# A change to a kernel

A Trainium2 kernel in Tile. Each change is traced through the code before it is run; then its result is given, and at the end why.

## The inputs

The reference program's inputs, by name, type and shape:

~~~text
x: float32 [4, 512, 512]
ctx_2048: float32 [4, 1024, 512]
mask_BxS2_bk0: bool [4, 1024]
g_xattn: float32 [2]
g_ffn: float32 [2]
L0_ffn_router_w: float32 [8, 512]
L0_ffn_wg: float32 [8, 512, 512]
L0_ffn_wu: float32 [8, 512, 512]
L0_ffn_wd: float32 [8, 512, 512]
L1_xattn_Wq: float32 [512, 512]
L1_xattn_bq: float32 [512]
L1_xattn_Wk: float32 [512, 512]
L1_xattn_bk: float32 [512]
L1_xattn_Wv: float32 [512, 512]
L1_xattn_bv: float32 [512]
L1_xattn_Wo: float32 [512, 512]
L1_xattn_bo: float32 [512]
L1_ffn_w1: float32 [8, 512, 2048]
L1_ffn_b1: float32 [8, 2048]
L1_ffn_w2: float32 [8, 2048, 512]
L1_ffn_b2: float32 [8, 512]
~~~

## The kernel

This version passes the check below. Parts that the changes do not touch are left out, as marked.

~~~python
from contextlib import ExitStack
import concourse.bass as bass
import concourse.tile as tile
from concourse import mybir
from concourse.masks import make_identity
from concourse._compat import with_exitstack
FP = mybir.dt.float32
BF = mybir.dt.bfloat16
F8 = mybir.dt.float8e4
U8 = mybir.dt.uint8
U32 = mybir.dt.uint32
AF = mybir.ActivationFunctionType
ALU = mybir.AluOpType
AX = mybir.AxisListType
PSUM = bass.MemoryType.PSUM
P = 128
# ... lines 17 to 47 left out
):
    nc = tc.nc
    B, S, D = x.shape
    M = mem.shape[1]
    E = wgT.shape[0]
    F = w1.shape[2]
    NT = S // P
    NK = D // P
    NM = M // P
    NF = F // P
    NH = 16
    HD = D // NH
    CAP = S // E
    HALF = 512
    def pool(stack, name, bufs=1, side=None, space=None):
        kw = {"name": name, "bufs": bufs}
        if side is not None:
            kw["side"] = side
        if space is not None:
            kw["space"] = space
        return stack.enter_context(tc.tile_pool(**kw))
# ... lines 69 to 72 left out
    ident_bf = const.tile([P, P], BF, tag="ident_bf", name="ident_bf")
# ... lines 74 to 79 left out
    for e in range(E):
        nc.gpsimd.memset(iota_e[:, e : e + 1], float(e))
    xs = []
    for b in range(B):
# ... lines 84 to 107 left out
    def ln_part(b, j, tag):
        if j == 0:
            mv_of[b] = stat.tile([P, NT, 2], FP, tag="mv", name=f"mv_{tag}_{b}", bufs=6)
        bn = stat.tile([P, 6], FP, tag="bn", name=f"bn_{tag}_{b}_{j}")
# ... lines 112 to 136 left out
    def ln_stats(b, tag, eng):
        mv = mv_of.pop(b)
        return mv[:, :, 0], rsqrt(mv[:, :, 1], NT, f"{tag}_{b}", eng)
# ... lines 140 to 149 left out
    NQ = B * NT
# ... lines 151 to 160 left out
    oh_all = sortp.tile([P, NQ, E], BF, tag="oh_all", name="oh_all")
# ... lines 162 to 166 left out
    earlier = sortp.tile([P, P], BF, tag="earlier", name="earlier")
# ... lines 168 to 172 left out
    ones_b = sortp.tile([P, P], BF, tag="ones_b", name="ones_b")
    nc.gpsimd.memset(ones_b, 1.0)
    room_e = sortp.tile([P, E], FP, tag="room_e", name="room_e")
    for e in range(E):
        nc.gpsimd.memset(room_e[:, e : e + 1], float(e * ROOM))
# ... lines 178 to 199 left out
    def place_of(n):
        return (n // NT + 1) % B, n % NT
    back_of = {}
    def fetch_row(back, b, j):
        t = ((b - 1) % B) * NT + j
# ... lines 205 to 209 left out
    def add_row(b, j, eng):
        xt = xs[b][:, j, :]
        eng.tensor_tensor(xt, xt, back_of.pop((b, j)), ALU.add)
# ... lines 213 to 221 left out
    memc = pool(late_stack, "memc")
# ... lines 223 to 226 left out
    def ln_tile(n, tag):
        b, j = place_of(n)
        bn = sst.tile([P, 6], FP, tag="bn", name=f"bn_{tag}_{n}")
        nc.vector.bn_stats(bn, xs[b][:, j, :])
        mv = sst.tile([P, 2], FP, tag="mv1", name=f"mv_{tag}_{n}")
        nc.vector.bn_aggr(mv, bn)
        ve = sst.tile([P, 1], FP, tag="ve1", name=f"ve_{tag}_{n}")
        nc.vector.tensor_scalar(ve, mv[:, 1:2], LN_EPS, None, ALU.add)
        lv = sst.tile([P, 1], FP, tag="lv1", name=f"lv_{tag}_{n}")
        nc.scalar.activation(lv, mv[:, 1:2], AF.Ln, bias=eps_t)
        r0 = sst.tile([P, 1], FP, tag="r01", name=f"r0_{tag}_{n}")
        nc.scalar.activation(r0, lv, AF.Exp, scale=-0.5)
        q0 = sst.tile([P, 1], FP, tag="q01", name=f"q0_{tag}_{n}")
        nc.vector.tensor_scalar(q0, r0, r0, ve, ALU.mult, ALU.mult)
        q1 = sst.tile([P, 1], FP, tag="q11", name=f"q1_{tag}_{n}")
        nc.vector.tensor_scalar(q1, q0, -0.5, 1.5, ALU.mult, ALU.add)
        rstd = sst.tile([P, 1], FP, tag=f"rs1{tag}", name=f"rstd_{tag}_{n}", bufs=4)
        nc.vector.tensor_scalar(rstd, q1, r0, None, ALU.mult)
        return mv, rstd
    def normalise_tile(dst, n, mv, rstd):
        b, j = place_of(n)
# ... lines 248 to 250 left out
    with ExitStack() as st:
        rawp = pool(st, "raw")
        wk = pool(st, "a_work", bufs=2)
        ps_s = pool(st, "a_ps_s", bufs=1, space=PSUM)
        ps_p = pool(st, "a_ps_p", bufs=2, space=PSUM)
        ps_1 = pool(st, "a_ps_1", bufs=1, space=PSUM)
        st.enter_context(
            tc.manual_schedule(engines={ET.PE, ET.Activation, ET.DVE, ET.Pool, ET.SP})
        )
        scale0 = 1.0 / float(D) ** 0.5
        mem_of, raw_of, asum_of, xn_of, xnT_of, pr_of, prT_of, s_of = (
# ... lines 262 to 265 left out
        def load_x(p):
            b = place_of(p * NT)[0]
            nc.sync.dma_start(out=xs[b], in_=x[b].rearrange("(t p) d -> p t d", p=P))
        def load_memT(p):
            b = place_of(p * NT)[0]
# ... lines 271 to 277 left out
        def load_first():
            b = place_of(0)[0]
# ... lines 280 to 284 left out
            t = memp.tile([P, NK, M], FP, tag="memT", name=f"memT_{b}", bufs=1)
            m = memp.tile([P, NM, D], FP, tag="mem", name=f"mem_{b}")
            nc.sync.dma_start(out=xs[b][:, 0, :], in_=x_0[:, 0, :])
            for h in range(M // HALF):
                for k in range(0, NK, 2):
                    nc.sync.dma_start(
                        out=t[:, k : k + 2, bass.ts(h, HALF)],
                        in_=memT_0[:, k : k + 2, bass.ts(h, HALF)],
# ... lines 293 to 300 left out
        def load_mem(p):
            b = place_of(p * NT)[0]
# ... lines 303 to 315 left out
        def set_valid(p):
# ... lines 317 to 320 left out
            else:
                junk = rawp.tile([P, NK * D], BF, tag="junk", name=f"junk_mk_{p}", bufs=1)
# ... lines 323 to 339 left out
        def weight_sum(q):
            asum = sst.tile([P, 1], FP, tag="asum", name=f"asum_{q}")
            junk = rawp.tile([P, NK * D], BF, tag="junk", name=f"junk_{q}", bufs=1)
            nc.scalar.activation(junk, raw_of[q], AF.Abs, accum_out=asum)
            asum_of[q] = asum
        def weight_scale(q):
            e, k = divmod(q, 3)
            tot = ps_1.tile([P, 512], FP, tag="tot", name=f"tot_{q}")
            nc.tensor.matmul(
                tot[:, 0:1], lhsT=ones, rhs=asum_of.pop(q), start=True, stop=True
# ... lines 350 to 359 left out
        def weight_store(q):
            e, k = divmod(q, 3)
            t = rawp.tile([P, NK * D], F8, tag="tern", name=f"t_{q}", bufs=3)
            nc.scalar.activation(t, raw_of.pop(q), AF.Copy, bias=-MAGIC, saturate=False)
# ... lines 364 to 371 left out
        def turn_x(n):
            xn = xn_of.pop(n)
            tp = ps_1.tile([P, NK, P], FP, tag="tpx", name=f"a_tp_{n}")
            for k in range(NK):
                nc.tensor.transpose(tp[:, k, :], xn[:, bass.ts(k, P)], ident)
            xnT = wk.tile([P, NK, P], FP, tag="xnT", name=f"a_xnT_{n}")
            nc.scalar.copy(xnT, tp)
            xnT_of[n] = xnT
        def scores(n):
            xnT, memT_t = xnT_of.pop(n), mem_of[n // NT][0]
            s_ps = ps_s.tile([P, M], FP, tag="s", name=f"a_s_{n}")
            for h in range(M // HALF):
                for k in range(NK):
                    nc.tensor.matmul(
                        s_ps[:, bass.ts(h, HALF)], lhsT=xnT[:, k, :],
                        rhs=memT_t[:, k, bass.ts(h, HALF)],
                        start=(k == 0), stop=(k == NK - 1),
                    )
            s_of[n] = s_ps
        def softmax(n):
# ... lines 392 to 394 left out
            nc.vector.tensor_tensor_reduce(
                out=pr, in0=s_of.pop(n), in1=bias, scale=scale0, scalar=-3.0e38,
# ... lines 397 to 403 left out
        def turn_p(n):
            pr = pr_of[n][0]
            prT = wk.tile([P, NM, P], FP, tag="prT", name=f"a_prT_{n}")
            for h in range(NM // 4):
                tp = ps_p.tile([P, 4, P], FP, tag="tp", name=f"a_tp2_{n}_{h}")
                for c in range(4):
                    nc.tensor.transpose(tp[:, c, :], pr[:, bass.ts(h * 4 + c, P)], ident)
                nc.scalar.copy(prT[:, bass.ts(h, 4), :], tp)
            prT_of[n] = prT
        def readout(n, between=None):
            prT, mem_t = prT_of.pop(n), mem_of[n // NT][1]
            o_ps = ps_1.tile([P, D], FP, tag="o", name=f"a_o_{n}")
            for c in range(NM):
# ... lines 417 to 420 left out
                if between is not None:
                    between(c)
            return o_ps
        def finish(n, o_ps):
            b, j = place_of(n)
            rr = sst.tile([P, 1], FP, tag="rr", name=f"a_rr_{n}")
            nc.vector.reciprocal(rr, pr_of.pop(n)[1])
# ... lines 428 to 432 left out
        def early_keys(ps, h, ks=range(NK)):
            for k in ks:
                nc.tensor.matmul(
                    ps[:, bass.ts(h, HALF)], lhsT=proj["k"][:, k, 0:P],
                    rhs=mem_of[B - 1][0][:, k, bass.ts(h, HALF)],
# ... lines 438 to 447 left out
        def route_2(n):
            xn, am = route_of[n]
            tp = ps_1.tile([P, NK, P], FP, tag="tpx", name=f"b_tp_{n}")
            for k in range(NK):
                nc.tensor.transpose(tp[:, k, :], xn[:, bass.ts(k, P)], ident)
            xnT = wk.tile([P, NK, P], FP, tag="bxnT", name=f"b_xnT_{n}", bufs=1)
            nc.scalar.copy(xnT, tp)
# ... lines 455 to 462 left out
            nc.vector.tensor_scalar(
                row[:, 0 : 2 * D].bitcast(BF), xn, -MAGIC, 127.0, ALU.add, ALU.min
# ... lines 465 to 488 left out
        def route_4(n):
# ... lines 490 to 504 left out
            else:
                total = sst.tile([P, E], BF, tag="oh_sum", name=f"b_ohsum_{n}")
# ... lines 507 to 520 left out
            row = route_of.pop(n)[1]
# ... lines 522 to 537 left out
        def warm(n, count):
            tot = ps_1.tile([P, 512], FP, tag="tot", name=f"tot_pe_{n}")
            for i in range(count):
                nc.tensor.matmul(
                    tot, lhsT=idle[:, 0:P], rhs=idle, start=(i == 0), stop=(i == count - 1)
                )
        idle = rawp.tile([P, 512], BF, tag="idle", name="idle_pe", bufs=1)
# ... lines 545 to 607 left out
        k0_ps = ps_s.tile([P, M], FP, tag="s", name="c_k_0")
# ... lines 609 to 616 left out
        v_all = memp.tile([P, NM, D], FP, tag="memT", name="c_v", bufs=1)
        acc_all = memp.tile([P, 4, 2, S], FP, tag="mem", name="c_acc")
        nc.scalar.activation(kT_all[:, 0, :], k0_ps, AF.Identity, bias=bk_t[:, 0:1])
    wk_t, wv_t, wq_t, wo_t = (proj[k] for k in "kvqo")
    memT_of = {0: mem_of[B - 1][0]}
    with ExitStack() as st:
        wk = pool(st, "b_work", bufs=2)
        wt_p = pool(st, "b_wt", bufs=3)
        ps_1 = pool(st, "b_ps_1", bufs=1, space=PSUM)
        ps_g = pool(st, "b_ps_g", bufs=2, space=PSUM)
        st.enter_context(
            tc.manual_schedule(engines={ET.PE, ET.Activation, ET.DVE, ET.Pool, ET.SP})
        )
        def small(shape, tag, dt=FP):
            return sortp.tile(shape, dt, tag=tag, name=f"b_{tag}")
        def per_tile(v):
            return v.unsqueeze(1).to_broadcast([P, NS, v.shape[-1]])
        def keys_0(o, n, ps, ks=range(NK)):
            for k in ks:
                nc.tensor.matmul(
                    ps, lhsT=wk_t[:, k, bass.ts(o, P)],
                    rhs=memT_of[0][:, k, bass.ts(n, HALF)],
                    start=(k == 0), stop=(k == NK - 1),
                )
            if k == NK - 1:
                nc.scalar.activation(
                    kT_all[:, o, bass.ts(n, HALF)], ps, AF.Identity, bias=bk_t[:, o : o + 1]
                )
        def values_0(c, ps, ks=range(NK)):
# ... lines 646 to 716 left out
        nc.vector.tensor_scalar(widx, expert, float(P), lane, ALU.mult, ALU.add)
# ... lines 718 to 738 left out
        def turn(src, tag, i, copy):
            tp = ps_1.tile([P, NK, P], BF, tag=f"t{tag[0]}", name=f"b_tp_{tag}_{i}")
            for k in range(NK):
                nc.tensor.transpose(tp[:, k, :], src[:, bass.ts(k, P)], ident_bf)
            dst = wk.tile([P, NK, P], BF, tag=tag, name=f"b_{tag}_{i}")
            copy(dst, tp)
            return dst
        def up(i):
            xT, w = xT_of.pop(i), wt_of[i]
            gu = []
            for m in range(2):
                ps = ps_g.tile([P, D], FP, tag=f"g{m}", name=f"b_g{m}_{i}")
# ... lines 751 to 768 left out
        def gate(i):
            r = h_of[i]
            h = wk.tile([P, D], FP, tag="h", name=f"b_h_{i}", bufs=3)
            nc.vector.tensor_tensor(h, gu_of.pop(i)[1], r, ALU.mult)
            hm = sst.tile([P, 1], FP, tag="hm", name=f"b_hm_{i}")
            nc.vector.tensor_reduce(hm, h, AX.X, ALU.max, apply_absolute_value=True)
            c1 = c_of.pop(i)
# ... lines 776 to 787 left out
        def whole_2(i):
            h, _ = h_of.pop(i)
            hi = wk.tile([P, D], BF, tag="hi", name=f"b_hi_{i}", bufs=3)
            nc.vector.tensor_scalar(hi, h, -MAGIC, 127.0, ALU.add, ALU.min)
            hi_of[i] = hi
        def down(i, hT, tag="y"):
# ... lines 794 to 796 left out
            w = wt_of.pop(i)
# ... lines 798 to 803 left out
        def store_y(i):
            y = wk.tile([P, D], FP, tag="y", name=f"b_ys_{i}", bufs=3)
            nc.scalar.activation(y, y_of.pop(i), AF.Copy, scale=cg_of.pop(i))
# ... lines 807 to 819 left out
            nc.vector.tensor_tensor(picked, ohs, per_tile(wsc[:, k]), ALU.mult)
            nc.vector.tensor_reduce(ws_all[:, k, :], picked, AX.X, ALU.add)
        mine = small([P, NQ, E], "mine")
        nc.vector.tensor_tensor(
            mine, oh_all, off.unsqueeze(1).to_broadcast([P, NQ, E]), ALU.mult
        )
        posf = small([P, NQ], "posf")
        nc.vector.tensor_reduce(posf, mine, AX.X, ALU.add)
        nc.vector.tensor_tensor(pos, posf, rank_all, ALU.add)
        terms_at = [0, 1, 2] + [i for i in range(4, NS) if i % 3]
        for i in range(-1, NS):
            if 3 <= i + 3 < NS:
                fetch(i + 3)
                fetch_w(i + 3)
            hT = None
            if 0 <= i - 3 < NS:
                hT = turn(hi_of.pop(i - 3), "hT", i - 3, nc.vector.tensor_copy)
            if 0 <= i - 4 < NS:
                store_y(i - 4)
            if 0 <= i - 2 < NS:
                whole_1(i - 2)
                whole_2(i - 2)
            if 0 <= i < NS:
                up(i)
                scales(i)
                square(i)
            if i + 1 < NS:
                row = row_of[i + 1][:, 0 : 2 * D].bitcast(BF)
                xT_of[i + 1] = turn(row, "xT", i + 1, nc.scalar.copy)
                if i == -1:
                    keys_0(1, 1, k_1b, range(2, NK))
            if i in terms_at:
                some_terms(terms_at.index(i))
            if hT is not None:
                down(i - 3, hT)
            if 0 <= i < NS:
                gate(i)
        i = NS - 1
        whole_1(i - 1)
        hT = turn(hi_of.pop(i - 2), "hT", i - 2, nc.scalar.copy)
        store_y(i - 3)
        k_2a = bank("g0", "k_2a")
        keys_0(2, 0, k_2a, range(0, 1))
        down(i - 2, hT)
        keys_0(2, 0, k_2a, range(1, 2))
        whole_1(i)
        whole_2(i - 1)
        whole_2(i)
        store_y(i - 2)
        hT = [
            turn(hi_of.pop(i - 1), "hT", i - 1, nc.vector.tensor_copy),
            turn(hi_of.pop(i), "xT", i, nc.vector.tensor_copy),
        ]
        down(i - 1, hT[0], "g1")
        down(i, hT[1], "g0")
        store_y(i - 1)
        store_y(i)
        keys_0(2, 0, k_2a, range(2, NK))
        keys_0(2, 1, bank("g1", "k_2b"))
        for j in range(NT):
            fetch_row(acc_all[:, j, 1, :], 0, j)
        def normal_0(j):
            mv, r0 = row_stats.pop(j)
            rstd = newton(mv[:, 1:2], r0, 1, f"c_{j}", nc.vector)
            nmr = stat.tile([P, 1], FP, tag="nmr1", name=f"nmr_r_{j}")
            nc.vector.tensor_scalar(nmr, mv[:, 0:1], rstd, -1.0, ALU.mult, ALU.mult)
            nc.scalar.activation(
                acc_all[:, j, 0, :], xs[0][:, j, :], AF.Identity, bias=nmr, scale=rstd
            )
        row_0(0)
        values_0(1, bank("y", "vp_1"))
        row_0(1)
        normal_0(0)
        values_0(2, bank("g0", "vp_2"))
        row_0(2)
        normal_0(1)
        row_0(3)
        normal_0(2)
        normal_0(3)
    sort_stack.close()
# ... lines 900 to 914 stand in the diff
        ET = mybir.EngineType
        st.enter_context(
            tc.manual_schedule(engines={ET.PE, ET.Activation, ET.DVE, ET.Pool})
        )
        NG = B * NK
        U = 16
        AHEAD = 21
        LAG = 4
        T0 = NG * U - AHEAD + 1
        R0 = T0 - 15
        ones_bf = big.tile([P, P], BF, tag="ones_bf", name="c_ones_bf")
        nc.gpsimd.memset(ones_bf, 1.0)
        pieces = []
        for i in range(2):
            t = big.tile([P, NT, 4, HD], BF, tag=f"pc{i}", name=f"c_pc_{i}")
            nc.gpsimd.memset(t, 0.0)
            pieces.append(t)
        kT_of = {g: kT_all[:, g % NK, :] for g in range(NG)}
        qT_of, oT_of = {}, {}
        mxn_of, mT_of, e_of, acc_of, ou_of, rec_of = {}, {}, {}, {}, {}, {}
        rstd_of, xn_of, xnT_of = {}, {}, {}
        o_bank = ps_o.tile([P, S], FP, tag="o", name="c_o")
        def load_memory(b):
            t = memc.tile([P, NK, M], FP, tag="memT", name=f"c_memT_{b}", bufs=1)
            nc.sync.dma_start(out=t, in_=memT[b].rearrange("(k p) m -> p k m", p=P))
            memT_of[b] = t
        def normal_act(tag, b, j):
            xn = wk.tile([P, D], FP, tag="xn", name=f"{tag}_xn_{b}_{j}")
            rstd, nmr = rstd_of[tag, b]
            nc.scalar.activation(
                xn, xs[b][:, j, :], AF.Identity, bias=nmr[:, j : j + 1],
                scale=rstd[:, j : j + 1],
            )
            return xn
        def row_scales(tag, b):
            mean, rstd = ln_stats(b, tag, nc.gpsimd)
            nmr = stat.tile([P, NT], FP, tag=f"nmr{tag}", name=f"nmr_{tag}_{b}", bufs=B - 1)
            nc.gpsimd.tensor_tensor(nmr, mean, rstd, ALU.mult)
            nc.gpsimd.tensor_scalar(nmr, nmr, -1.0, None, ALU.mult)
            rstd_of[tag, b] = rstd, nmr
        def normalise_q(b, j):
            if j == 0:
                xnT_of[b] = [
                    big.tile([P, 2, S], FP, tag="e", name=f"c_xnT_{b}_{i}", bufs=EB)
                    for i in range(2)
                ]
# ... lines 961 to 967 stand in the diff
                evacuate(i // by_act, xnT_of[b][i][:, :, bass.ts(j, P)], tp[:, 2 * i : 2 * i + 2, :])
# ... lines 969 to 975 stand in the diff
                        start=(k == 0), stop=(k == NK - 1),
                    )
                qT = big.tile([P, S], FP, tag="qT", name=f"c_qT_{b}_{o}", bufs=6)
                nc.vector.tensor_scalar(
                    qT, ps, bq_t[:, o : o + 1], scale1, ALU.add, ALU.mult
                )
                qT_of[b * NK + o] = qT
        open_of = {}
        def part(h):
            return range(NK) if h is None else range(2 * h, 2 * h + 2)
# ... lines 986 to 992 stand in the diff
                    ps, lhsT=wk_t[:, k, bass.ts(o, P)],
                    rhs=memT_of[b][:, k, bass.ts(n, HALF)],
                    start=(k == 0), stop=(k == NK - 1),
                )
            if h == 0:
                return
            del open_of["k", g, n]
            nc.scalar.activation(
                kT_of[g][:, bass.ts(n, HALF)], ps, AF.Identity, bias=bk_t[:, o : o + 1]
            )
# ... lines 1003 to 1009 stand in the diff
                nc.tensor.matmul(
                    ps, lhsT=memT_of[b][:, k, bass.ts(c, P)], rhs=wv_t[:, k, :],
                    start=(k == 0), stop=(k == NK - 1),
                )
            if h == 0:
                return
            del open_of["v", b, c]
# ... lines 1017 to 1023 stand in the diff
                        start=(o == 0), stop=(o == NK - 1),
                    )
                y = wk.tile([P, D], FP, tag="xn", name=f"c_y_{b}_{j}")
# ... lines 1027 to 1032 stand in the diff
            if t >= 0 and t < NG * U:
                g, k = divmod(t, U)
                c, p = divmod(k, 2)
                todo_t = (2 * p, 2 * p + 1) if t < T0 else range(4)
            u = t + AHEAD
            if u < NG * U:
                gs, ks = divmod(u, U)
                jn, ph = divmod(ks, 2)
                j, n = divmod(jn, 2)
                if ks == 0:
                    mxn_of[gs] = stat.tile(
# ... lines 1044 to 1063 stand in the diff
                    s_of[i], lhsT=qT_of[gs][r, bass.ts(j, P)],
                    rhs=kT_of[gs][r, bass.ts(n, HALF)], start=True, stop=True,
                )
            for i in todo_t:
                r = slice(i * HD, (i + 1) * HD)
                nc.tensor.matmul(
                    t_of[i], lhsT=kT_of[g][r, bass.ts(c, P)], rhs=qT_of[g][r, :],
                    start=False, stop=True,
                )
            for m, i in enumerate(todo_t):
                if m % 2 == 0:
                    e_of[t + m // 2] = e_t = big.tile(
                        [P, 2, S], FP, tag="e", name=f"c_e_{t + m // 2}", bufs=EB
                    )
                nc.scalar.activation(e_t[:, i % 2, :], t_of[i], AF.Exp)
            for i in todo_s:
# ... lines 1080 to 1085 stand in the diff
            nc.vector.tensor_reduce(mm, mxn, AX.X, ALU.max)
            nm = stat.tile([P, NT, 4], FP, tag="cnm", name=f"c_nm_{g}")
            nc.gpsimd.tensor_scalar(nm, mm, -1.0, None, ALU.mult)
            for i in range(3):
                nc.gpsimd.tensor_copy(pc[:, :, :, i], nm)
# ... lines 1091 to 1097 stand in the diff
                )
            mT = wk.tile([P, S], BF, tag="mT", name=f"c_mT_{g}")
            nc.scalar.copy(mT, tp.rearrange("p j q -> p (j q)"))
            mT_of[g] = mT
        def weigh(g, c, h):
            b, o = divmod(g, NK)
            hs = bass.ts(h, S // 2)
            for i in range(4):
                nc.tensor.matmul(
                    o_bank[i * HD : (i + 1) * HD, hs],
                    lhsT=v_all[:, c, bass.ts(o * 4 + i, HD)],
                    rhs=e_of[g * U + 2 * c + i // 2][:, i % 2, hs],
                    start=(c == 0 and h == 0), stop=(c == NM - 1 and h == 1),
                )
            if c == NM - 1 and h == 1:
                ou_of[g] = wk.tile([P, S], FP, tag="ou", name=f"c_ou_{g}", bufs=1)
                nc.scalar.copy(ou_of[g], o_bank)
        one_chain = [g for g in range(2, NG - 2) if g not in (3, 7, 11)]
        chains = []
        def add_chunks(t):
            g, k = divmod(t, U)
            c, p = divmod(k, 2)
            if c == 0 or (g == NG - 1 and c >= NM - 2):
                return
            if c == 4 and (g not in one_chain or p == 0):
                return
            eng = nc.vector if t >= T0 else nc.gpsimd
            h = 1 if g in one_chain else c // 4
            if c == 1 or c == 5 and g not in one_chain:
                turn = chains.count(p) % 2
                chains.append(p)
                acc = acc_all[:, 2 * turn + p]
                acc_of[g, h, p] = acc
                eng.tensor_tensor(acc, e_of[t - 2], e_of[t], ALU.add)
            else:
# ... lines 1133 to 1139 stand in the diff
                    (e_of[g * U + 2 * c], e_of[g * U + 2 * c + 1]) for c in (NM - 2, NM - 1)
                ]
            for n, term in enumerate(terms):
                for i in range(4):
                    nc.tensor.matmul(
                        ps[i * HD : (i + 1) * HD, :], lhsT=ones[:, 0:HD],
                        rhs=term[i // 2][:, i % 2, :],
                        start=(n == 0), stop=(n == len(terms) - 1),
                    )
            if h == 1 and g == NG - 1:
                return ps
            if h == 0 or g in one_chain:
                rec_of[g] = wk.tile([P, S], FP, tag="rec", name=f"c_rec_{g}", bufs=1)
                nc.scalar.copy(rec_of[g], ps)
            else:
                nc.vector.tensor_tensor(rec_of[g], rec_of[g], ps, ALU.add)
        def divide(g, q):
            rq = rec_of[g][:, bass.ts(q, P)]
            nc.vector.reciprocal(rq, rq)
            if q == NT - 1:
                oT = big.tile([P, S], FP, tag="oT", name=f"c_oT_{g}", bufs=5)
                eng = nc.vector if g == NG - 2 else nc.gpsimd
                eng.tensor_tensor(oT, ou_of.pop(g), rec_of[g], ALU.mult)
                oT_of[g] = oT
        out_of, tp_of = {}, {}
        def reuse_memory():
            t = memc.tile([P, 2, NK, D], FP, tag="memT", name="c_wo_d_w", bufs=1)
            nc.sync.dma_start(out=t[:, 0], in_=WoT.rearrange("(k p) o -> p k o", p=P))
            nc.sync.dma_start(
                out=t[:, 1], in_=w1[0, :, 0:D].rearrange("(k p) f -> p k f", p=P)
            )
            xt = w3p.tile([P, NK, B, S], FP, tag="w3", name="d_xnT")
            return t[:, 0], t[:, 1], xt
        def normal_d(b, j, mean, rstd):
            xn = wk.tile([P, D], FP, tag="xn", name=f"d_xn_{b}_{j}")
            nc.vector.tensor_scalar(
                xn, xs[b][:, j, :], mean, rstd, ALU.subtract, ALU.mult
# ... lines 1177 to 1183 stand in the diff
                return tp
            leave_d(tp, b, j, eng)
        def leave_d(tp, b, j, eng):
            dst = d_xnT[:, :, b, bass.ts(j, P)]
            if eng is nc.scalar:
                nc.scalar.copy(dst, tp)
            else:
                nc.vector.tensor_copy(dst, tp)
        def ln_last(j):
            bn = stat.tile([P, 6], FP, tag="bn", name=f"bn_e_{j}")
            nc.vector.bn_stats(bn, xs[B - 1][:, j, :])
            mv = stat.tile([P, 2], FP, tag="mv1", name=f"mv_e_{j}", bufs=4)
# ... lines 1196 to 1202 stand in the diff
                    start=(o == 0), stop=False,
                )
            out_of[j] = ps
        def out_end(j):
            nc.tensor.matmul(
                out_of[j], lhsT=oT_of[NG - 1][:, bass.ts(j, P)], rhs=wo_last[:, NK - 1, :],
                start=False, stop=True,
            )
            xt = xs[B - 1][:, j, :]
            nc.vector.scalar_tensor_tensor(
                xt, out_of.pop(j), gate_x1, xt, ALU.mult, ALU.add
            )
        def divide_last(j, ps):
            q = bass.ts(j, P)
            g = NG - 1
            if j == 0:
                oT_of[g] = big.tile([P, S], FP, tag="oT", name=f"c_oT_{g}", bufs=5)
            rq = rec_of[g][:, q]
            nc.vector.tensor_tensor(rq, rq, ps[:, q], ALU.add)
            nc.vector.reciprocal(rq, rq)
            nc.vector.tensor_tensor(oT_of[g][:, q], ou_of[g][:, q], rq, ALU.mult)
        LEAD = AHEAD + 2
        early = {}
        for i, (f, args) in enumerate(
            [(project_v, (0, c)) for c in (6, 7)] + [(project_k, (3, n)) for n in range(2)]
        ):
            for h in range(2):
                if (i, h) != (0, 0):
                    early[4 * i + 2 * h - AHEAD + 1] = (f, args, h)
        stats_at = {89: ("c", 2), 121: ("d", 0), 153: ("c", 3), 185: ("d", 1), 217: ("d", 2)}
        xnT_of[0] = [
            big.tile([P, 2, S], FP, tag="e", name=f"c_xnT_0_{i}", bufs=EB) for i in range(2)
        ]
        for j in range(NT):
            xn_of[0, j] = acc_all[:, j, 0, :]
            turn_q(0, j, 2 if j < NT - 1 else 1)
# ... lines 1239 to 1244 stand in the diff
                    b = d // (NK * U)
                    normalise_q(b, j)
                d = t + LEAD + NT - j
                if d % (NK * U) == 0 and 1 <= d // (NK * U) < B:
                    turn_q(d // (NK * U), j)
            if (t + LEAD) % U == 0 and 0 <= t + LEAD < NG * U:
                g = (t + LEAD) // U
                if g >= NK:
                    for q in range(NT):
                        divide((t - 24) // U, q)
                    if t // U in one_chain:
                        acc = acc_of[t // U, 1, 0]
                        nc.vector.tensor_tensor(acc, acc, e_of[t - 1], ALU.add)
                if t in stats_at:
                    tag, b = stats_at[t]
                    for j in range(NT):
                        ln_part(b, j, tag)
                if g % NK == 0:
                    project_q(g // NK)
                if g >= NK:
                    project_k(g, 0)
                    project_k(g, 1)
            d = t - R0
            if 2 <= d < 14:
                leave_d(
                    tp_of.pop(d - 2), *divmod(d - 2, NT), (nc.vector, nc.scalar)[d % 2]
                )
            if 0 <= d < 12:
                b, j = divmod(d, NT)
                xn_of[b, j] = normal_act("d", b, j)
            if t >= -AHEAD and (t < T0 or t % 2 == 0):
                score_pairs(t)
            if t - 1 in stats_at:
                tag, b = stats_at[t - 1]
                row_scales(tag, b)
            if t in early:
                f, args, h = early[t]
                f(*args, h)
            for b, w, d in [(1, 4, t + LEAD)] + [(b, 8, t + 84 - b * NK * U) for b in (2, 3)]:
                if 0 <= d < 4 * w and d % w == 0:
                    back = (
                        acc_all[:, d // w, 0, :] if b == 1 else
                        wk.tile([P, D], FP, tag="xn", name=f"b_back_{b}_{d}")
                    )
                    fetch_row(back, b, d // w)
                if 0 <= d < 4 * w and d % w == w // 2 + 1:
                    add_row(b, d // w, nc.gpsimd)
                if b == 1 and w < d < 5 * w and d % w == 1:
                    ln_part(b, d // w - 1, "c")
                if b == 1 and d == 4 * w + 3:
                    row_scales("c", b)
            if (t + 6) % U == 0 and 0 <= (t + 6) // U < NG:
                split_maxima((t + 6) // U)
            if 0 <= t < NG * U:
                add_chunks(t)
            if (t + 2) % U == 0 and 0 <= (t + 2) // U < NG:
                turn_maxima((t + 2) // U)
            if 0 <= t - LAG < NG * U:
                g, k = divmod(t - LAG, U)
                if k == 0 and g % NK == 0 and g:
                    for c in range(NM):
                        project_v(g // NK, c)
                if t < T0:
                    weigh(g, k // 2, k % 2)
                elif t % 2 == 0:
                    weigh(g, k // 2, 0)
                    weigh(g, k // 2, 1)
            d = t - R0 - 1
            if 0 <= d < 12:
                b, j = divmod(d, NT)
                tp_of[d] = turn_d(ps_s, "s", b, j, xn_of.pop((b, j)), None)
            d = t - 2 * LAG
            if 0 <= d < NG * U - 1 and (d % U == 15 or d % U == 7 and d // U not in one_chain):
                sum_chunks(d // U, d % U // 8)
            if (t + LEAD) % (NK * U) == (NK - 1) * U and 0 <= t:
                b = (t + LEAD) // (NK * U) + 1
                if b < B:
                    load_memory(b)
            d = t - 24
            if d >= 0 and d % U < NT and d // U in (0, NG - 3, NG - 2):
                divide(d // U, d % U)
            d = t - 29
            if 0 <= d < (NG - 1) * U and d % (NK * U) == (NK - 1) * U:
                project_out(d // (NK * U))
            if t == NG * U - 38:
                wo_last, w1_first, d_xnT = reuse_memory()
            if t == NG * U - 49:
                nc.vector.tensor_scalar(bo_t, bo_t, gate_x1, None, ALU.mult)
            d = t - (NG * U - 48)
            if 0 <= d < 4 * NT and d % 4 == 0:
                xt = xs[B - 1][:, d // 4, :]
                nc.gpsimd.tensor_tensor(xt, xt, bo_t, ALU.add)
        out_begin(0)
        ps = sum_chunks(NG - 1, 1)
# ... lines 1339 to 1342 left out
        xn = normal_d(B - 1, 0, *ln_last(0))
# ... lines 1344 to 1348 left out
        turn_d(ps_s, "s", B - 1, 0, xn, nc.scalar)
# ... lines 1350 to 1352 left out
    with ExitStack() as st:
        wp = pool(st, "d_w", bufs=8)
        wk = pool(st, "d_work", bufs=2)
        ps_t = pool(st, "d_ps_t", bufs=2, space=PSUM)
        ps_h = pool(st, "d_ps_h", bufs=3, space=PSUM)
        ps_o = pool(st, "d_ps_o", bufs=2, space=PSUM)
# ... lines 1359 to 1361 left out
        for j in range(1, NT):
            xn = normal_d(B - 1, j, *ln_last(j))
            turn_d(ps_t, "tp", B - 1, j, xn, (nc.vector, nc.scalar)[j % 2])
        for e in range(E):
            w1c, w2c = [], []
            for n in range(NW):
# ... lines 1368 to 1370 left out
                t = wp.tile([P, NK, FW], FP, tag="w", name=f"d_w1_{e}_{n}")
# ... lines 1372 to 1375 left out
            for n in range(NW):
                t = wp.tile([P, NF // NW, D], FP, tag="w", name=f"d_w2_{e}_{n}")
# ... lines 1378 to 1383 left out
            hT = wk.tile([P, NF, B * CAP], FP, tag="hT", name=f"d_hT_{e}")
            for f in range(NF):
                ps = ps_h.tile([P, 512], FP, tag="h", name=f"d_h_{e}_{f}")
                n, fo = divmod(f, NF // NW)
                for k in range(NK):
                    nc.tensor.matmul(
                        ps[:, 0 : B * CAP],
# ... lines 1391 to 1394 left out
                nc.scalar.activation(
                    hT[:, f, :], ps[:, 0 : B * CAP], AF.Gelu, bias=b1_t[:, e, f : f + 1]
# ... lines 1397 to 1399 left out
            rows = slice(r0, r0 + CAP)
            for half in range(B * CAP // P):
                last = e == E - 1 and half == B * CAP // P - 1
                for o in ((slice(0, D // 2), slice(D // 2, D)) if last else (slice(0, D),)):
                    ps = ps_o.tile([P, D], FP, tag="o", name=f"d_o_{e}_{half}_{o.start}")
# ... lines 1405 to 1412 left out
                    elif half == 0:
                        nc.vector.tensor_scalar(b2_t, b2_t, gate_f1, None, ALU.mult)
                        for b in range(B):
# ... lines 1416 to 1428 left out
def kernel(**inputs):
# ... lines 1430 to 1432 left out
    a = {k: np.asarray(v) for k, v in inputs.items()}
    E, _, F = a["L1_ffn_w1"].shape
# ... lines 1435 to 1458 left out
    arrays = {f"in_{k}": np.ascontiguousarray(v) for k, v in arrays.items()}
    nc = bacc.Bacc("TRN2", target_bir_lowering=False, num_devices=1)
    args = [
        nc.dram_tensor(k, v.shape, mybir.dt.from_np(v.dtype), kind="ExternalInput").ap()
        for k, v in arrays.items()
    ]
    args.append(nc.dram_tensor("out_0", a["x"].shape, FP, kind="ExternalOutput").ap())
# ... lines 1466 to 1469 left out
~~~

## The check

Each version is built for the chip and then run in the instruction-level simulator with its race detector on. The run must end, and the outputs must be finite and agree with the reference within bounds. A version can fail by a data race, a semaphore race, a deadlock, NaN or inf, wrong values, a read of memory that it has not written, or a refusal by the build. The simulator fills memory that was never written with NaN and refuses most reads of bytes that still belong to an earlier tile. Tile gives a tile its slot at its first write; tiles of one tag take their slots in the order in which the code first writes them, while other ready work may be reordered; a deadlock over slots is found when the kernel is built. The race detector takes semaphore waits and drains, with what follows from them, as order. Queue order serves between TensorE's matmuls and transposes, except in the row-tile case below; on another engine it does not order a compute instruction's write after an earlier compute instruction's read, whatever the distance. It also counts as data races, when nothing orders them, two engines on one PSUM bank and 32-partition quadrant, reads included; two matmuls from different row tiles of one tiling mode into one bank and quadrant; and two Pool instructions in which different Q7 cores both read or both write the same 16 partitions, the cores being counted from each operand's start partition. A wait on an engine's compute instruction covers its earlier compute instructions. Most reads of SBUF or PSUM bytes last written under another tensor's name are refused, padding included.

## Change 1, to the kernel above

~~~diff
--- before.py
+++ after.py
@@ -900,15 +900,20 @@
     with ExitStack() as st:
         big = pool(st, "c_big")
         wk = pool(st, "c_work", bufs=2)
-        class Ring:
+        class Places:
             def __init__(self, pool_, count):
-                self.pool_, self.count, self.given = pool_, count, 0
-            def tile(self, shape, dtype, tag, name):
+                self.pool_, self.until, self.now, self.given = pool_, [-1e3] * count, -1e3, 0
+                self.place_of = {}
+            def tile(self, shape, dtype, name, until=1.2):
                 self.given += 1
-                return self.pool_.tile(
-                    shape, dtype, tag=f"{tag}{self.given % self.count}", name=name, bufs=1
-                )
-        ps_s = ps_t = Ring(pool(st, "c_ps_r", bufs=1, space=PSUM), 7)
+                k = min(range(len(self.until)), key=lambda k: self.until[k])
+                self.until[k] = self.now + until + 1e-4 * self.given
+                tile_ = self.pool_.tile(shape, dtype, tag=f"s{k}", name=name, bufs=1)
+                self.place_of[name] = k
+                return tile_
+            def expect(self, name, until):
+                self.until[self.place_of[name]] = self.now + until
+        ps_s = Places(pool(st, "c_ps_r", bufs=1, space=PSUM), 7)
         ps_o = pool(st, "c_ps_o", bufs=1, space=PSUM)
         scale1 = 1.0 / float(HD) ** 0.5
         EB = 9
@@ -961,7 +966,7 @@
             xn_of[b, j] = normal_act("c", b, j)
         def turn_q(b, j, by_act=1):
             xn = xn_of.pop((b, j))
-            tp = ps_s.tile([P, 4, P], FP, tag="s", name=f"c_tpx_{b}_{j}")
+            tp = ps_s.tile([P, 4, P], FP, name=f"c_tpx_{b}_{j}")
             for k in range(NK):
                 nc.tensor.transpose(tp[:, k, :], xn[:, bass.ts(k, P)], ident)
             for i in range(2):
@@ -969,7 +974,7 @@
         def project_q(b):
             xnT = xnT_of.pop(b)
             for o in range(NK):
-                ps = ps_s.tile([P, 512], FP, tag="s", name=f"c_q_{b}_{o}")
+                ps = ps_s.tile([P, 512], FP, name=f"c_q_{b}_{o}")
                 for k in range(NK):
                     nc.tensor.matmul(
                         ps, lhsT=wq_t[:, k, bass.ts(o, P)], rhs=xnT[k // 2][:, k % 2, :],
@@ -986,7 +991,9 @@
         def project_k(g, n, h=None):
             b, o = divmod(g, NK)
             if h != 1:
-                open_of["k", g, n] = ps_s.tile([P, 512], FP, tag="s", name=f"c_k_{g}_{n}")
+                open_of["k", g, n] = ps_s.tile(
+                    [P, 512], FP, name=f"c_k_{g}_{n}", until=1.2 if h is None else 3.5
+                )
             ps = open_of["k", g, n]
             for k in part(h):
                 nc.tensor.matmul(
@@ -1003,7 +1010,7 @@
         def project_v(b, c, h=None, ps=None):
             if h != 1:
                 open_of["v", b, c] = ps or ps_s.tile(
-                    [P, 512], FP, tag="s", name=f"c_vp_{b}_{c}"
+                    [P, 512], FP, name=f"c_vp_{b}_{c}", until=1.2 if h is None else 3.5
                 )
             ps = open_of["v", b, c]
             for k in part(h):
@@ -1017,7 +1024,7 @@
             nc.scalar.copy(v_all[:, c, :], ps)
         def project_out(b):
             for j in range(NT):
-                ps = ps_s.tile([P, 512], FP, tag="s", name=f"c_out_{b}_{j}")
+                ps = ps_s.tile([P, 512], FP, name=f"c_out_{b}_{j}")
                 for o in range(NK):
                     nc.tensor.matmul(
                         ps, lhsT=oT_of[b * NK + o][:, bass.ts(j, P)], rhs=wo_t[:, o, :],
@@ -1027,6 +1034,21 @@
                 nc.vector.tensor_tensor(y, ps, bo_t, ALU.add)
                 nc.vector.scalar_tensor_tensor(
                     xs[b][:, j, :], y, gate_x1, xs[b][:, j, :], ALU.mult, ALU.add
+                )
+        begun_of = {}
+        def begin_t(t, heads, ahead):
+            return {
+                i: ps_s.tile(
+                    [P, S], FP, name=f"c_t_{t}_{i}", until=50.0 if ahead else 1.05 + 0.31 * m
+                )
+                for m, i in enumerate(heads)
+            }
+        def add_maxima(t, t_of, qs, start):
+            for i, tile_ in t_of.items():
+                r = slice(i * HD, i * HD + 3)
+                nc.tensor.matmul(
+                    tile_[:, qs], lhsT=ones_bf[r, :], rhs=mT_of[t // U][r, qs],
+                    start=start, stop=False,
                 )
         def score_pairs(t):
             todo_t = todo_s = ()
@@ -1044,20 +1066,19 @@
                         [P, NT, 4, 2], FP, tag="cmxn", name=f"c_mxn_{gs}"
                     )
                 todo_s = (2 * ph, 2 * ph + 1)
-            s_of, t_of = {}, {}
-            for kind, i in (
-                [("s", i) for i in todo_s[:1]] + [("t", i) for i in todo_t]
-                + [("s", i) for i in todo_s[1:]]
-            ):
-                if kind == "s":
-                    s_of[i] = ps_s.tile([P, HALF], FP, tag="s", name=f"c_s_{u}_{i}")
-                else:
-                    t_of[i] = ps_t.tile([P, S], FP, tag="s", name=f"c_t_{t}_{i}")
-            for i in todo_t:
-                r = slice(i * HD, i * HD + 3)
-                nc.tensor.matmul(
-                    t_of[i], lhsT=ones_bf[r, :], rhs=mT_of[g][r, :], start=True, stop=False
-                )
+            s_of = {}
+            begun = t in begun_of
+            t_of = begun_of.pop(t, {})
+            for m, i in enumerate(t_of):
+                ps_s.expect(f"c_t_{t}_{i}", 1.05 + 0.31 * m)
+            for n_, i in enumerate(todo_s):
+                s_of[i] = ps_s.tile(
+                    [P, HALF], FP, name=f"c_s_{u}_{i}", until=(0.97, 1.34)[n_]
+                )
+            if not begun:
+                t_of = begin_t(t, todo_t, False)
+            if todo_t:
+                add_maxima(t, t_of, slice(S // 2 if begun else 0, S), not begun)
             for i in todo_s:
                 r = slice(i * HD, (i + 1) * HD)
                 nc.tensor.matmul(
@@ -1080,6 +1101,10 @@
                 nc.vector.tensor_reduce(
                     mxn_of[gs][:, j, i, n : n + 1], s_of[i], AX.X, ALU.max
                 )
+            if 0 <= t < R0 - 1 and (t + 1) % U:
+                heads = [i for i in range(4) if i not in todo_t]
+                begun_of[t + 1] = begin_t(t + 1, heads, True)
+                add_maxima(t + 1, begun_of[t + 1], slice(0, S // 2), True)
         def split_maxima(g):
             mxn, pc = mxn_of.pop(g), pieces[g % 2]
             mm = stat.tile([P, NT, 4], FP, tag="cmm", name=f"c_mm_{g}")
@@ -1091,7 +1116,7 @@
                 if i < 2:
                     nc.gpsimd.tensor_tensor(nm, nm, pc[:, :, :, i], ALU.subtract)
         def turn_maxima(g):
-            tp = ps_s.tile([P, NT, P], BF, tag="s", name=f"c_mtp_{g}")
+            tp = ps_s.tile([P, NT, P], BF, name=f"c_mtp_{g}")
             for j in range(NT):
                 nc.tensor.transpose(
                     tp[:, j, :], pieces[g % 2][:, j].rearrange("p i d -> p (i d)"), ident_bf
@@ -1133,7 +1158,9 @@
                 acc = acc_of[g, h, p]
                 eng.tensor_tensor(acc, acc, e_of[t], ALU.add)
         def sum_chunks(g, h):
-            ps = ps_s.tile([P, S], FP, tag="s", name=f"c_sum_{g}_{h}")
+            ps = ps_s.tile(
+                [P, S], FP, name=f"c_sum_{g}_{h}", until=20.0 if g == NG - 1 and h == 1 else 1.3
+            )
             terms = [(acc_of[g, h, 0], acc_of[g, h, 1])]
             if g == NG - 1 and h == 1:
                 terms += [
@@ -1177,7 +1204,10 @@
             )
             return xn
         def turn_d(pool_, tag, b, j, xn, eng):
-            tp = pool_.tile([P, NK, P], FP, tag=tag, name=f"d_tp_{b}_{j}")
+            if pool_ is ps_s:
+                tp = ps_s.tile([P, NK, P], FP, name=f"d_tp_{b}_{j}", until=1.6)
+            else:
+                tp = pool_.tile([P, NK, P], FP, tag=tag, name=f"d_tp_{b}_{j}")
             for k in range(NK):
                 nc.tensor.transpose(tp[:, k, :], xn[:, bass.ts(k, P)], ident)
             if eng is None:
@@ -1196,7 +1226,7 @@
             nc.vector.bn_aggr(mv, bn)
             return mv[:, 0:1], rsqrt(mv[:, 1:2], 1, f"e_{j}", nc.vector)
         def out_begin(j):
-            ps = ps_s.tile([P, 512], FP, tag="s", name=f"c_out_{B - 1}_{j}")
+            ps = ps_s.tile([P, 512], FP, name=f"c_out_{B - 1}_{j}", until=20.0)
             for o in range(NK - 1):
                 nc.tensor.matmul(
                     ps, lhsT=oT_of[NG - NK + o][:, bass.ts(j, P)], rhs=wo_last[:, o, :],
@@ -1239,6 +1269,7 @@
             if j == 1:
                 project_v(0, 6, 0, o_bank)
         for t in range(-LEAD, NG * U + LAG):
+            ps_s.now = float(t)
             for j in range(NT):
                 d = t + LEAD + NT + 1 - j
                 if d % (NK * U) == 0 and 1 <= d // (NK * U) < B:
~~~

### Trace

1. The diff, hunk by hunk.
 - `Ring` becomes `Places`: seven PSUM tags `s0`..`s6`, each `bufs=1`. The tag is the place with the least `until`, and `expect` rewrites an `until`.
 - `turn_q`, `project_q`, `project_k`, `project_v`, `project_out`: the tag argument goes. `until` is 1.2, or 3.5 for halves.
 - New `begun_of`, `begin_t` and `add_maxima`: tiles `c_t_{t}_{i}` and bf16 matmuls into a column slice.
 - `score_pairs`: takes begun tiles, calls `expect`, allocates the `s` tiles, adds the maxima for the remaining columns, and at its end begins tiles for `t + 1`.
 - `turn_maxima`: the tag argument goes. `sum_chunks`, `turn_d`, `out_begin`: new `until` values.
 - The main loop sets `ps_s.now = float(t)`.

2. Constants. Heads use `i * HD` for four heads over 128 partitions, so HD = 32, D = 512 and NK = 4. `tp` of `[P, 4, P]` fills the place of a `[P, 512]` tile, which is one 2 KiB bank. S = 512 fp32 is also one bank, and NT = 4. Seven places plus `o_bank` make 8 banks, as before. `for b, w, d in [(1, ...)] + [... (2, 3)]` and `1 <= ... < B` give B = 4. Hence NG = 16, NG*U = 256, T0 = 256 - 21 + 1 = 236, R0 = 221.

3. Does starting on half a bank spoil the accumulation? `add_maxima(t + 1, ..., slice(0, S // 2), True)` clears the bank's bits and sets them on columns 0-255. The later call has `start=not begun`, that is False, on columns 256-511, where the bits are clear, so it overwrites. The Trainium skill's PSUM page states exactly this: clearing covers the whole bank, and a matmul without the first flag overwrites where the bit is clear. The head's matmul with `start=False` then adds on all 512 columns. The values are right.

4. Do row tiles mix in one bank? `r = slice(i * HD, i * HD + 3)` and `kT_of[g][r, ...]` with `r` of head i both start at partition 32i. One tile keeps one row tile throughout. This closes.

5. Is `mT_of` written before the early read? A tile is begun only when `(t + 1) % U` is nonzero, so t and t + 1 share g. `mT_of[g]` was used at t itself. `turn_maxima` for g runs at 16g - 2, before that. The heads also match: at t = 40, k = 8, p = 0, todo_t = (0, 1), heads = [2, 3]; at t = 41, p = 1 and todo_t = (2, 3). This closes too.

6. An ordinary trip, t = 43. At the start, the two begun tiles hold `until` = 42 + 50 = 92. `expect` lowers them to 44.05 and 44.36. The places of trip 42 hold about 42.99, 43.36, 43.05 and 43.36 or less, and their readers are already in the code. `s_of` takes two of the five free places and `begin_t(44, ...)` takes two more. No live tile is taken.

7. Halves held open with `until` 3.5: the `early` keys are 4i + 2h - 20, from -18 to -6. Each gap between halves is 2 trips, and no `begun_of` exists at negative t. Seven places suffice there.

8. Does any group of allocations before `score_pairs` raise the free places above the value that `expect` gives? The block under `(t + LEAD) % U == 0` runs before `score_pairs(t)`. With LEAD = 23 that is t = 9, 25, 41, ... At t = 9 and 25, g = 2 and 3, so it makes no allocations. At t = 41, g = 64 / 16 = 4: `project_q(1)` allocates 4 tiles, then `project_k(4, 0)` and `project_k(4, 1)` allocate 2, all with `until` 1.2.

9. State at the start of t = 41. Trip 40 ended with `begin_t(41, [2, 3], True)`, since 0 <= 40 < 220 and 41 % 16 = 9. So two places hold about 90, with `c_t_41_2` and `c_t_41_3` already written on columns 0-255. The other five hold values from trip 40 or earlier: at most 40 + 1.36 plus a few hundredths. `given` is a few hundred at most, so 1e-4 * given stays below 0.05.

10. The six allocations of t = 41: the first five take the five free places, each now 41 + 1.2 + about 0.02 = 42.22. The sixth retakes the least of these, again about 42.22. The two begun places remain near 90. Every tile whose place was retaken so far has its readers in the code, so nothing blocks yet.

11. Then `score_pairs(41)`. `ps_s.expect(f"c_t_{t}_{i}", 1.05 + 0.31 * m)` runs first: `c_t_41_2` falls to 42.05 and `c_t_41_3` to 42.36. Next, `s_of[i] = ps_s.tile(...)`; u = 62 < 256, so `todo_s` has two heads. The least `until` is 42.05, which is the place of `c_t_41_2`. The first score tile `c_s_62_*` therefore gets the same tag with `bufs=1` while `c_t_41_2` is still in use.

12. Does some order release it in time? The code writes the rest of `c_t_41_2` through `add_maxima`, then the first matmul of the `s` tile, and only afterwards the matmul into `t_of[i]` from `kT_of`, then `nc.scalar.activation(e_t[:, i % 2, :], t_of[i], AF.Exp)`. The `s` matmul needs the slot, so it waits for the release of `c_t_41_2`. That release waits for the exp, which waits for a matmul standing behind the `s` matmul on PE. `tc.manual_schedule(engines={ET.PE, ...})` keeps PE in code order. Both are PE instructions, so the cycle closes.

13. Could the cycle be missed because the sixth allocation leaves a lower place? A place would need to be below 42.05. All five were assigned with `now` = 41 and 1.2, so none is. Trips such as t = 57, with only `project_k` twice, leave three low places and are harmless; g = 8 and 12 repeat the fault.

14. The remaining places. The `project_v` group of eight comes after `score_pairs`, when the only live tiles are the ahead ones near t + 50; harmless. `out_begin` and the last `sum_chunks` carry 20.0 and stay out of reach for their short tail.

15. Weighing. The accumulation, row tiles and maxima are sound. The slot choice at t = 41 makes a wait cycle that depends on no timing, and slot deadlocks are found at the build, before any value or race matters. The forecast is a deadlock.

Verdict before the run: it deadlocks (chance of passing: 4 in 100).

### Result

The version deadlocked.

~~~text
DeadlockException: Deadlock detected!
Tile c_memT_2_7093 (needed by I-7094, InstDMACopy from kernel.py::944) is waiting for a slot of tag 'memT' of pool 'memc' (bufs=1); all of that tag's slots are held by c_memT_1_5329.
Tile c_s_62_0_5778 (needed by I-5782, InstMatmult from kernel.py::1084) is waiting for a slot of tag 's2' of pool 'c_ps_r' (bufs=1); all of that tag's slots are held by c_t_41_2_5723.
If the tiles on a line above must be live at the same time, raise bufs= for their tag or give some of them another tag.
  line 1497, in kernel: with tile.TileContext(nc) as tc:
~~~

## Trying a fix

Steps 11 and 12 found it. At t = 41, `expect` marked `c_t_41_2` down to 42.05 below the six projections' 42.2, so `c_s_62_0` took its tag `s2` before its last matmul and exp. The waiting `c_memT_2` follows from the blocked PE. Allocation must precede `expect`.

~~~diff
--- before.py
+++ after.py
@@ -1070,12 +1070,12 @@
             begun = t in begun_of
             t_of = begun_of.pop(t, {})
+            for i in todo_s:
+                s_of[i] = ps_s.tile([P, HALF], FP, name=f"c_s_{u}_{i}", until=50.0)
+            if not begun:
+                t_of = begin_t(t, todo_t, False)
             for m, i in enumerate(t_of):
                 ps_s.expect(f"c_t_{t}_{i}", 1.05 + 0.31 * m)
             for n_, i in enumerate(todo_s):
-                s_of[i] = ps_s.tile(
-                    [P, HALF], FP, name=f"c_s_{u}_{i}", until=(0.97, 1.34)[n_]
-                )
-            if not begun:
-                t_of = begin_t(t, todo_t, False)
+                ps_s.expect(f"c_s_{u}_{i}", (0.97, 1.34)[n_])
             if todo_t:
                 add_maxima(t, t_of, slice(S // 2 if begun else 0, S), not begun)
~~~

At t = 41 the begun tiles now stay near 90 while both score tiles are placed. With `until=50.0` the second score tile also avoids the first one's 41.97. At most two begun and two score tiles are protected out of seven places, and where nothing was begun, two score and two `c_t` tiles fit as well. Lowering the values afterwards affects only tiles whose readers come before the next allocation. The left-out tail and a fault hidden by the deadlock remain as risks. Chance of passing: 86 in 100.

The patched version passed the check.

The pass confirms that placing the score tiles before `expect` clears the build's cycle and that no second fault was hidden, though the patched version was not run on a chip. The patch cures the fault and keeps the early start. The need for `until=50.0` in the new order is unproven. The forecast's "two score and two `c_t` tiles" holds up to t = 234, since score tiles need t + 21 < 256; t = 235 places two `c_t` tiles and no score tile, and a call at an even t from T0 = 236 to 254 places four `c_t` tiles and no score tile.

## Why change 1 failed

A one-buffer slot must not be given to a new tile while the old tile's last reader, or an instruction that this reader waits for, still stands behind the new tile's first write on an engine kept in code order. Here the reader is the exp, and the instruction behind the write is the `kT_of` matmul on PE. The rule comes from `bufs=1`, the `min` over `until`, PE in `manual_schedule`, and the message. Before the change, `Ring` handed out seven places in turn, and each `c_t` tile was allocated and read within one `score_pairs` call, with at most four tiles placed there.

On a chip. The build stops while the instructions are being ordered, so no program exists and nothing reaches a chip.

The trace in hindsight. The forecast of a deadlock was right. Step 11 decided it, with step 10 supplying the high estimates and step 12 the cycle. The passing run of the patched version bears out steps 3, 4 and 5 for the simulator, since the half-bank start, the row tiles and `mT_of` are untouched by the repair. The repetition at g = 8 and 12 in step 13 follows from the code, but the failing version never ran that far, because the build stops. The trace left out the `memT` line and the `turn_q` allocations at t = 37 to 40; neither alters the result.

To carry over. When code picks one-buffer slots by an estimated release time, recompute every estimate at each trip with extra allocations, and check that the lowest estimate never belongs to a tile whose last reader depends on an instruction that an engine kept in code order runs after the new tile's first write. Lowering an estimate early is harmless while enough free places stay below it, as at t = 43.
